# A change to a kernel

A Trainium2 kernel in raw Bass. Each change is traced through the code before it is run; then its result is given, and at the end why.

## The inputs

From the reference program:

~~~python
kernel_name = 'mk_seq_postln_d1_jaxref_r8_74b03e'
~~~

The reference program's inputs, by name, type and shape:

~~~text
L0_attn_x: float32 [8, 1024, 128]
L0_attn_Wq: float32 [128, 128]
L0_attn_bq: float32 [128]
L0_attn_Wk1: float32 [128, 128]
L0_attn_bk1: float32 [128]
L0_attn_Wk2: float32 [128, 128]
L0_attn_bk2: float32 [128]
L0_attn_Wv1: float32 [128, 128]
L0_attn_bv1: float32 [128]
L0_attn_Wv2: float32 [128, 128]
L0_attn_bv2: float32 [128]
L0_attn_g1: float32 [16]
L0_attn_g2: float32 [16]
L0_attn_g3: float32 [16]
L0_attn_g4: float32 [16]
L0_attn_ln_g: float32 [128]
L0_attn_ln_b: float32 [128]
L0_attn_Wo: float32 [128, 128]
L0_attn_bo: float32 [128]
L0_ffn_router_w: float32 [8, 128]
L0_ffn_router_b: float32 [8]
L0_ffn_w1: float32 [8, 128, 512]
L0_ffn_b1: float32 [8, 512]
L0_ffn_w2: float32 [8, 512, 128]
L0_ffn_b2: float32 [8, 128]
L0_ffn_gamma: float32 [128]
L0_ffn_beta: float32 [128]
~~~

## The kernel

This version passes the check below.

~~~python
from contextlib import ExitStack
import concourse.bass as bass
from concourse import mybir
BATCHES, SEQ, C, HEADS, FF = 8, 1024, 128, 16, 512
HEAD = C // HEADS
EPS = 1e-5
TILE = 128
SEQ_TILES = SEQ // TILE
TILES = 4
GROUP = TILES * TILE
SEQ_GROUPS = SEQ // GROUP
GROUPS = BATCHES * SEQ_GROUPS
FCH = FF // 128
XW = C + 2
EARLY = 5
def build(nc, x, Wq, bq, Wk1, bk1, Wk2, bk2, Wv1, bv1, Wv2, bv2, g1, g2, g3, g4, ln_g, ln_b, Wo, bo,
          w1, b1, w2, b2, gamma, beta, out):
    f32 = mybir.dt.float32
    f32r = mybir.dt.float32r
    ALU = mybir.AluOpType
    ACT = mybir.ActivationFunctionType
    x_v = x.rearrange("b (p t) c -> b p t c", t=SEQ_TILES)
    out_v = out.rearrange("b (p t) c -> b p t c", t=SEQ_TILES)
    ctx = ExitStack()
    with ctx:
        def sb(name, shape, dt=f32):
            return ctx.enter_context(nc.sbuf_tensor(name, shape, dt))
        def bank(name):
            return ctx.enter_context(nc.psum_tensor(name, [128, 512], f32))
        def sem(name):
            return ctx.enter_context(nc.semaphore(name))
        ident = sb("ident", [128, 128])
        ones = sb("ones", [128, 128])
        center = sb("center", [128, 2, 128])
        spread64 = sb("spread64", [128, 128], f32r)
        head_mask = sb("head_mask", [128, 128])
        w_raw = sb("w_raw", [128, 6, 128])
        AqT = sb("AqT", [128, XW])
        A_kv = sb("A_kv", [128, 5, 128])
        WoT = sb("WoT", [128, 128])
        Wog = sb("Wog", [128, 128])
        bv_rows = sb("bv_rows", [128, 2, 128])
        nbv_rows = sb("nbv_rows", [128, 2, 128])
        vec_rows = sb("vec_rows", [3, 128])
        late_rows = sb("late_rows", [6, 128])
        g_row = sb("g_row", [1, 4, HEADS])
        scale_row = sb("scale_row", [1, 128])
        cols = sb("cols", [128, 9])
        g_rows = sb("g_rows", [128, 4, HEADS])
        gmask = sb("gmask", [128, 4, 128])
        lnb_wide = sb("lnb_wide", [128, 128])
        bo_rows = sb("bo_rows", [128, 128])
        u_rows = sb("u_rows", [128, 128])
        w1_sb = sb("w1_sb", [128, FF])
        w1_hi = sb("w1_hi", [128, FF], f32r)
        w1_lo = sb("w1_lo", [128, FF], f32r)
        w2_sb = sb("w2_sb", [128, FCH, C])
        b2_rows = sb("b2_rows", [128, C])
        gamma_rows = sb("gamma_rows", [128, C])
        beta_rows = sb("beta_rows", [128, C])
        eps_col = sb("eps_col", [128, 1])
        warm = sb("warm", [128, 1])
        minus = sb("minus", [128, TILES])
        X = sb("X", [128, BATCHES, SEQ_TILES, XW])
        G_sb = sb("G_sb", [128, BATCHES, XW])
        E_sb = sb("E_sb", [128, 2, 128])
        V_sb = sb("V_sb", [128, 2, 128])
        S_sb = sb("S_sb", [128, 2, 128])
        gv = sb("gv", [128, 2, 128])
        T_sb = sb("T_sb", [128, 2, 128])
        S12 = sb("S12", [128, 128])
        S12g = sb("S12g", [128, 2, 128])
        M_half = sb("M_half", [128, 128])
        M_sb = sb("M_sb", [128, 128])
        PT_sb = sb("PT_sb", [128, XW])
        PQ_hi = sb("PQ_hi", [128, 512], f32r)
        PQ_lo = sb("PQ_lo", [128, 256], f32r)
        xT_hi = sb("xT_hi", [128, GROUP], f32r)
        xT_lo = sb("xT_lo", [128, GROUP], f32r)
        z_sq = sb("z_sq", [128, TILES, C])
        z_sum = sb("z_sum", [128, TILES])
        xu = [sb(f"xu{i}", [128, TILES, C]) for i in range(2)]
        std1 = sb("std1", [128, TILES])
        rstd1 = sb("rstd1", [128, TILES])
        st2 = sb("st2", [128, TILES // 2, 6])
        std2 = sb("std2", [128, TILES])
        rstd2 = sb("rstd2", [128, TILES])
        x1 = sb("x1", [128, TILES, C])
        x1T_hi = sb("x1T_hi", [128, GROUP], f32r)
        x1T_lo = sb("x1T_lo", [128, GROUP], f32r)
        x1b2 = [sb(f"x1b2{i}", [128, TILES, C]) for i in range(2)]
        x1beta = [sb(f"x1beta{i}", [128, TILES, C]) for i in range(2)]
        hT = sb("hT", [128, FCH, GROUP])
        st3 = sb("st3", [128, TILES // 2, 6])
        std3 = sb("std3", [128, TILES])
        rstd3 = sb("rstd3", [128, TILES])
        y2n = sb("y2n", [128, TILES, C])
        y2g = sb("y2g", [128, TILES, C])
        y3 = [sb(f"y3{i}", [128, TILES, C]) for i in range(2)]
        st4 = sb("st4", [128, TILES // 2, 6])
        std4 = sb("std4", [128, TILES])
        rstd4 = sb("rstd4", [128, TILES])
        mr4 = sb("mr4", [128, TILES])
        nb4 = sb("nb4", [128, TILES])
        res = [sb(f"res{i}", [128, TILES, C]) for i in range(2)]
        turn_ps = bank("turn_ps")
        z_ps = [bank("z_ps0"), bank("z_ps1")]
        up_ps = [bank("up_ps0"), bank("up_ps1"), bank("up_ps2")]
        down_ps = bank("down_ps")
        prep_ps = bank("prep_ps")
        last_ps = [down_ps[:, 0:2 * C], prep_ps[:, 0:2 * C]]
        vec_ps = z_ps[0][:, 0:67]
        late_ps = z_ps[1][:, 128:134]
        u_ps = z_ps[0][:, 128:256]
        zw_ps = z_ps[1][:, 0:128]
        kv_ps = z_ps[1][:, :].rearrange("p (j c) -> p j c", c=128)
        kv_loaded = sem("kv_loaded")
        bv_loaded = sem("bv_loaded")
        vec_loaded = sem("vec_loaded")
        vec_turned = sem("vec_turned")
        late_loaded = sem("late_loaded")
        late_turned = sem("late_turned")
        late_ready = sem("late_ready")
        PQfix_out = sem("PQfix_out")
        cols_ready = sem("cols_ready")
        bo_loaded = sem("bo_loaded")
        qo_loaded = sem("qo_loaded")
        ffn_rows = sem("ffn_rows")
        x_loaded = [sem(f"x_loaded{b}") for b in range(BATCHES)]
        res_free = [sem("res_free0"), sem("res_free1")]
        const_set = sem("const_set")
        consts = sem("consts")
        kv_turned = sem("kv_turned")
        o_turned = sem("o_turned")
        lnb_ready = sem("lnb_ready")
        WoT_ready = sem("WoT_ready")
        center_ready = sem("center_ready")
        A_ready = sem("A_ready")
        u_done = sem("u_done")
        zw_done = sem("zw_done")
        zw_ready = sem("zw_ready")
        nbv_ready = sem("nbv_ready")
        masks_ready = sem("masks_ready")
        AqT_ready = sem("AqT_ready")
        u_ready = sem("u_ready")
        gram_done = sem("gram_done")
        ev_done = sem("ev_done")
        s_done = sem("s_done")
        pt_done = sem("pt_done")
        p_done = sem("p_done")
        xT_done = sem("xT_done")
        z_done = sem("z_done")
        x1T_done = sem("x1T_done")
        up_done = sem("up_done")
        down_done = sem("down_done")
        G_out = sem("G_out")
        PT_out = sem("PT_out")
        PQhi_out = sem("PQhi_out")
        xThi_out = sem("xThi_out")
        sq_out = sem("sq_out")
        std1_out = sem("std1_out")
        std2_out = sem("std2_out")
        std3_out = sem("std3_out")
        std4_out = sem("std4_out")
        x1hi_out = sem("x1hi_out")
        relu_out = sem("relu_out")
        EV_out = sem("EV_out")
        S_out = sem("S_out")
        w1_split = sem("w1_split")
        x1lo_out = sem("x1lo_out")
        xTlo_out = sem("xTlo_out")
        PQlo_out = sem("PQlo_out")
        r1_out = sem("r1_out")
        y1_out = sem("y1_out")
        st2_out = sem("st2_out")
        r2_out = sem("r2_out")
        x1_out = sem("x1_out")
        y2_out = sem("y2_out")
        st3_out = sem("st3_out")
        r3_out = sem("r3_out")
        y2n_out = sem("y2n_out")
        st4_out = sem("st4_out")
        r4_out = sem("r4_out")
        mr4_out = sem("mr4_out")
        nb4_out = sem("nb4_out")
        res_out = sem("res_out")
        end_y2 = sem("end_y2")
        end_st3 = sem("end_st3")
        end_std3 = sem("end_std3")
        end_r3 = sem("end_r3")
        end_y2n = sem("end_y2n")
        end_y2g = [sem("end_y2g0"), sem("end_y2g1")]
        end_y3 = [sem("end_y30"), sem("end_y31")]
        end_st4 = sem("end_st4")
        end_std4 = sem("end_std4")
        end_r4 = sem("end_r4")
        end_res = sem("end_res")
        xu_out = sem("xu_out")
        m_step = sem("m_step")
        M_out = sem("M_out")
        x1b2_out = sem("x1b2_out")
        x1beta_out = sem("x1beta_out")
        y2g_out = sem("y2g_out")
        y3_out = sem("y3_out")
        def wait(eng, s, value):
            if isinstance(value, int) and value <= 0:
                return
            eng.wait_ge(s, value)
        def two(stats, k):
            return stats[:, :, k:6:3]
        def pairs(t, i):
            return t[:, 2 * i:2 * i + 2, :].rearrange("p t c -> p c t")
        def y1_tile(t):
            return z_ps[t // 2][:, t % 2 * 256 + C:t % 2 * 256 + 256]
        def y1_pairs(i):
            return z_ps[i][:, :].rearrange("p (t c) -> p c t", c=2 * C)[:, C:2 * C, :]
        def y2_tile(t):
            return down_ps[:, t * C:(t + 1) * C]
        def y2_pairs(i):
            return down_ps[:, 2 * i * C:(2 * i + 2) * C].rearrange("p (t c) -> p c t", c=C)
        def y2_last(h, t):
            return last_ps[h][:, t * C:(t + 1) * C]
        def row(v):
            return v.rearrange("(o c) -> o c", o=1)
        def spread(v):
            return v.rearrange("(o c) -> o c", o=1).to_broadcast([128, C])
        def gram_bank(b):
            return {1: up_ps[2], 2: up_ps[0], 3: up_ps[1], 4: up_ps[0]}.get(b, prep_ps)
        def ev_bank(b):
            return up_ps[2] if b == 1 else prep_ps
        def rows(t, n=TILES):
            return t.unsqueeze(1).to_broadcast([128, n, 128])
        def head_cols():
            return head_mask[:, :].rearrange("p (h j) -> p h j", j=HEAD).unsqueeze(1).to_broadcast([128, 4, HEADS, HEAD])
        def half_y3(eng, h):
            two_tiles, own = slice(2 * h, 2 * h + 2), (GROUPS - 1) % 2
            eng.wait_ge(end_y2n, h + 1)
            eng.tensor_tensor(y2g[:, two_tiles, :], y2n[:, two_tiles, :], rows(gamma_rows[:, :], 2), ALU.mult).then_inc(end_y2g[h], 1)
            eng.wait_ge(end_y2g[h], 1)
            eng.wait_ge(x1beta_out, GROUPS)
            eng.tensor_tensor(y3[own][:, two_tiles, :], y2g[:, two_tiles, :], x1beta[own][:, two_tiles, :], ALU.add).then_inc(end_y3[h], 1)
        def s_out(dve, b):
            wait(dve, EV_out, b + 1)
            wait(dve, s_done, b + 1)
            for j in range(2):
                last = dve.scalar_tensor_tensor(out=S_sb[:, j, :], in0=V_sb[:, 1 - j, :],
                                                scalar=cols[:, j:j + 1],
                                                in1=prep_ps[:, j * 128:(j + 1) * 128],
                                                op0=ALU.mult, op1=ALU.add)
            last.then_inc(S_out, 1)
        def prepare(eng, b):
            eng.wait_ge(EV_out, b + 1)
            wait(eng, pt_done, b)
            eng.wait_ge(masks_ready, 1)
            k = b * 4
            eng.tensor_tensor(gv[:, :, :], V_sb[:, :, :], gmask[:, 0:2, :], ALU.mult).then_inc(m_step, 1)
            if b == 0:
                s_out(eng, 0)
            eng.wait_ge(S_out, b + 1)
            eng.tensor_tensor(S12[:, :], S_sb[:, 0, :], S_sb[:, 1, :], ALU.mult).then_inc(m_step, 1)
            wait(eng, m_step, k + 2)
            eng.tensor_tensor(T_sb[:, :, :], S_sb[:, :, :], gv[:, :, :], ALU.mult).then_inc(m_step, 1)
            eng.tensor_tensor(S12g[:, :, :], rows(S12[:, :], 2), gmask[:, 2:4, :], ALU.mult).then_inc(m_step, 1)
            wait(eng, m_step, k + 4)
            eng.tensor_tensor(M_half[:, :], T_sb[:, 0, :], T_sb[:, 1, :], ALU.add).then_inc(M_out, 1)
            wait(eng, M_out, b * 2 + 1)
            eng.tensor_tensor(M_sb[:, :], M_half[:, :], S12g[:, 0, :], ALU.add).then_inc(M_out, 1)
        class Step:
            def __init__(self, n):
                self.n, self.s = n, n % 2
                def has(k):
                    return 0 <= n + k < GROUPS
                self.cur, self.prev, self.prev2 = has(0), has(-1), has(-2)
                self.last = n == GROUPS - 1
                self.nxt, self.nxt2 = has(1), has(2)
                self.prep = n == -1 or (n != 0 and n % 2 == 0 and has(2))
                self.ready = 1 if n == 0 else self.prepared() if self.prep and n != -1 else None
                self.gram = n % 2 == 1 and has(3) and self.seq(3) >= EARLY
            def prepared(self):
                return self.n + 2 if self.n < 0 else self.seq(2)
            def seq(self, k):
                return (self.n + k) // SEQ_GROUPS
        def run_steps(body):
            for n in range(-2, GROUPS):
                body(Step(n))
        VECTORS = 16 * (4 + 3)
        LATE_VECTORS = 16 * 3
        FFN_ROWS = 16 * 5
        block = ctx.enter_context(nc.Block())
        @block.sync
        def _(sp):
            def load_x(b):
                sp.dma_start(X[:, b, :, 0:C], x_v[b, :, :, :]).then_inc(x_loaded[b], 16)
            for g in range(SEQ_GROUPS):
                sp.sem_inc(res_free[g], 16)
            load_x(0)
            for i, w in enumerate((Wk1, Wk2)):
                sp.dma_start(w_raw[:, 2 + i, :], w[:, :]).then_inc(kv_loaded, 16)
            for b in range(1, BATCHES):
                load_x(b)
            def store(b):
                for g in range(1 if b == BATCHES - 1 else SEQ_GROUPS):
                    wait(sp, res_out, b * SEQ_GROUPS + (g + 1))
                    sp.dma_start(out_v[b, :, g * TILES:(g + 1) * TILES, :], res[g][:, :, :]).then_inc(res_free[g], 16)
            for b in range(BATCHES):
                store(b)
            for h in range(2):
                t = TILES + 2 * h
                sp.wait_ge(end_res, h + 1)
                sp.dma_start(out_v[BATCHES - 1, :, t:t + 2, :], res[1][:, 2 * h:2 * h + 2, :]).then_inc(res_free[1], 16)
            sp.wait_ge(res_free[0], 16 * (BATCHES + 1))
            sp.wait_ge(res_free[1], 16 * (BATCHES + 2))
        @block.gpsimd
        def _(pool):
            pool.memset(ident[:, :], 0.0).then_inc(const_set, 1)
            pool.memset(head_mask[:, :], 1.0).then_inc(const_set, 1)
            pool.wait_ge(const_set, 1)
            pool.affine_select(out=ident[:, :], in_=ident[:, :], compare_op=ALU.not_equal, fill=1.0, base=0,
                               pattern=[[-1, 128]], channel_multiplier=1).then_inc(consts, 1)
            pool.memset(X[:, :, :, C:C + 1], 1.0)
            pool.memset(X[:, :, :, C + 1:XW], 0.0)
            pool.memset(ones[:, :], 1.0)
            pool.memset(center[:, 0, :], -1.0 / C)
            pool.memset(eps_col[:, :], EPS)
            pool.memset(minus[:, :], -1.0)
            pool.memset(scale_row[:, :], 1.0 / (SEQ * SEQ))
            pool.memset(AqT[:, C + 1:XW], 0.0).then_inc(consts, 1)
            pool.wait_ge(const_set, 2)
            blocks = head_mask[:, :].rearrange("p (h j) -> p h j", j=HEAD)
            pool.affine_select(out=blocks, in_=blocks, compare_op=ALU.is_ge, fill=0.0, base=0,
                               pattern=[[-HEAD, HEADS], [0, HEAD]], channel_multiplier=1).then_inc(const_set, 1)
            pool.wait_ge(const_set, 3)
            pool.affine_select(out=blocks, in_=blocks, compare_op=ALU.is_ge, fill=0.0, base=HEAD - 1,
                               pattern=[[HEAD, HEADS], [0, HEAD]], channel_multiplier=-1).then_inc(const_set, 1)
            for i, w in enumerate((Wo, Wq)):
                pool.dma_start(w_raw[:, 4 + i, :], w[:, :]).then_inc(qo_loaded, 16)
            for i, v in enumerate((ln_g, ln_b)):
                pool.dma_start(late_rows[i:i + 1, :], row(v)).then_inc(late_loaded, 16)
            pool.dma_start(late_rows[2:6, :], b1[0, :].rearrange("(k c) -> k c", c=128)).then_inc(late_loaded, 16)
            pool.dma_start(bo_rows[:, :], spread(bo)).then_inc(bo_loaded, 16)
            for dst, v in ((b2_rows, b2[0, :]), (beta_rows, beta), (gamma_rows, gamma)):
                pool.dma_start(dst[:, :], spread(v)).then_inc(ffn_rows, 16)
            pool.dma_start(w1_sb[:, :], w1[0, :, :]).then_inc(ffn_rows, 16)
            pool.dma_start(w2_sb[:, :, :], w2[0, :, :].rearrange("(k p) c -> p k c", p=128)).then_inc(ffn_rows, 16)
            pool.wait_ge(const_set, 4)
            pool.wait_ge(cols_ready, 1)
            pool.tensor_tensor(gmask[:, :, :].rearrange("p i (h j) -> p i h j", j=HEAD),
                               g_rows[:, :, :].unsqueeze(3).to_broadcast([128, 4, HEADS, HEAD]),
                               head_cols(), ALU.mult).then_inc(masks_ready, 1)
            def result_bias(m):
                wait(pool, r4_out, m + 1)
                wait(pool, res_out, m)
                pool.tensor_tensor(mr4[:, :].rearrange("p (i t) -> p i t", t=2), two(st4, 1),
                                   rstd4[:, :].rearrange("p (i t) -> p i t", t=2), ALU.mult).then_inc(mr4_out, 1)
                wait(pool, mr4_out, m + 1)
                pool.tensor_tensor(nb4[:, :], mr4[:, :], minus[:, :], ALU.mult).then_inc(nb4_out, 1)
            def body(st):
                n, s = st.n, st.s
                if st.prep and st.n >= 0:
                    prepare(pool, st.prepared())
                    if st.prev2:
                        result_bias(n - 2)
                if st.prev and not st.last:
                    wait(pool, y2n_out, n)
                    pool.tensor_tensor(y2g[:, :, :], y2n[:, :, :], rows(gamma_rows[:, :]), ALU.mult).then_inc(y2g_out, 1)
                    wait(pool, y2g_out, n)
                    wait(pool, x1beta_out, n)
                    wait(pool, res_out, n - 2)
                    pool.tensor_tensor(y3[(s - 1) % 2][:, :, :], y2g[:, :, :], x1beta[(s - 1) % 2][:, :, :], ALU.add).then_inc(y3_out, 1)
                if st.prev2 and not st.prep:
                    result_bias(n - 2)
                if st.nxt2:
                    m = n + 2
                    b, g = st.seq(2), s
                    pool.wait_ge(x_loaded[b], 16)
                    if st.n == -2:
                        pool.wait_ge(u_ready, 1)
                    wait(pool, y1_out, m - 1)
                    pool.tensor_tensor(xu[s % 2][:, :, :], X[:, b, g * TILES:(g + 1) * TILES, 0:C],
                                       rows(u_rows[:, :]), ALU.add).then_inc(xu_out, 1)
                if st.n == -1:
                    prepare(pool, 1)
                if st.nxt:
                    m = n + 1
                    wait(pool, x1_out, m + 1)
                    if st.n == -1:
                        pool.wait_ge(ffn_rows, FFN_ROWS)
                    wait(pool, y2_out, m - 1)
                    pool.tensor_tensor(x1b2[(s + 1) % 2][:, :, :], x1[:, :, :], rows(b2_rows[:, :]), ALU.add).then_inc(x1b2_out, 1)
                    wait(pool, y3_out, m - 1)
                    pool.tensor_tensor(x1beta[(s + 1) % 2][:, :, :], x1[:, :, :], rows(beta_rows[:, :]), ALU.add).then_inc(x1beta_out, 1)
            run_steps(body)
            half_y3(pool, 0)
        @block.scalar
        def _(act):
            for i, w in enumerate((Wv1, Wv2)):
                act.dma_start(w_raw[:, i, :], w[:, :]).then_inc(kv_loaded, 16)
            for i, v in enumerate((bk1, bk2, bq)):
                act.dma_start(vec_rows[i:i + 1, :], row(v)).then_inc(vec_loaded, 16)
            for i, g in enumerate((g1, g3, g4, g2)):
                act.dma_start(g_row[:, i, :], row(g)).then_inc(vec_loaded, 16)
            for i, v in enumerate((bv1, bv2)):
                act.dma_start(bv_rows[:, i, :], spread(v)).then_inc(bv_loaded, 16)
            act.wait_ge(consts, 2)
            act.activation(warm[:, :], eps_col[:, :], ACT.Sqrt)
            act.activation(spread64[:, :], ones[:, :], ACT.Copy, scale=1.0 / 64)
            def less_bv():
                act.wait_ge(bv_loaded, 16 * 2)
                act.activation(nbv_rows[:, 0, :], bv_rows[:, 1, :], ACT.Copy, scale=float(SEQ))
                act.activation(nbv_rows[:, 1, :], bv_rows[:, 0, :], ACT.Copy, scale=float(SEQ)).then_inc(nbv_ready, 1)
            def output_weights():
                act.wait_ge(consts, 2)
                act.wait_ge(late_ready, 1)
                act.activation(lnb_wide[:, :], ones[:, :], ACT.Copy, scale=cols[:, 4:5]).then_inc(lnb_ready, 1)
                act.wait_ge(o_turned, 1)
                act.activation(WoT[:, :], down_ps[:, 0:128], ACT.Copy).then_inc(WoT_ready, 1)
                act.activation(Wog[:, :], down_ps[:, 0:128], ACT.Copy, scale=cols[:, 3:4]).then_inc(WoT_ready, 1)
                act.wait_ge(zw_done, 1)
                act.activation(center[:, 1, :], zw_ps, ACT.Copy).then_inc(zw_ready, 1)
            def std(src, dst, done, scale):
                act.activation(dst[:, :], src, ACT.Sqrt, bias=eps_col[:, :], scale=scale).then_inc(done, 1)
            def squares(m):
                wait(act, r1_out, m)
                for t in range(TILES):
                    if t % 2 == 0:
                        wait(act, z_done, m * 2 + (t // 2 + 1))
                    act.activation(z_sq[:, t, :], z_ps[t // 2][:, t % 2 * 256:t % 2 * 256 + C], ACT.Square,
                                   accum_out=z_sum[:, t:t + 1]).then_inc(sq_out, 1)
                wait(act, sq_out, m * TILES + TILES)
                std(z_sum[:, :], std1, std1_out, 1.0 / C)
            def PT_copy(b):
                wait(act, pt_done, b + 1)
                wait(act, p_done, b)
                act.activation(PT_sb[:, :], prep_ps[:, 0:XW], ACT.Copy).then_inc(PT_out, 1)
            def PQ_upper(b):
                wait(act, p_done, b + 1)
                wait(act, z_done, b * (SEQ_GROUPS * 2))
                act.activation(PQ_hi[:, :], prep_ps[:, :], ACT.Copy).then_inc(PQhi_out, 1)
            def result(m, buf, q):
                wait(act, nb4_out, m + 1)
                wait(act, res_free[buf], 16 * (q + 1))
                for t in range(TILES):
                    last = act.activation(res[buf][:, t, :], y3[buf][:, t, :], ACT.Identity,
                                          scale=rstd4[:, t:t + 1], bias=nb4[:, t:t + 1])
                last.then_inc(res_out, 1)
            def xT_upper(m):
                wait(act, xT_done, m + 1)
                wait(act, z_done, m * 2)
                wait(act, xTlo_out, m)
                act.activation(xT_hi[:, :], turn_ps[:, :], ACT.Copy).then_inc(xThi_out, 1)
            def gram_out(b):
                wait(act, gram_done, b + 1)
                act.activation(G_sb[:, b, :], gram_bank(b)[:, 0:XW], ACT.Copy).then_inc(G_out, 1)
            def relu(st, k):
                n = st.n
                wait(act, up_done, n * FCH + (k + 1))
                act.activation(hT[:, k, :], up_ps[k % len(up_ps)][:, :], ACT.Relu, bias=cols[:, 5 + k:6 + k]).then_inc(relu_out, 1)
            def body(st):
                n, s = st.n, st.s
                if st.n == -2:
                    gram_out(0)
                    less_bv()
                    xT_upper(0)
                    output_weights()
                    gram_out(1)
                if st.prev:
                    wait(act, st3_out, n)
                    std(two(st3, 2), std3, std3_out, 1.0 / C)
                if st.nxt:
                    squares(n + 1)
                if st.cur:
                    if st.n == 0:
                        act.wait_ge(ffn_rows, FFN_ROWS)
                    relu(st, 0)
                    relu(st, 1)
                    relu(st, 2)
                    relu(st, 3)
                if st.nxt2 and st.n >= 0:
                    xT_upper(n + 2)
                if st.n == -1:
                    xT_upper(1)
                    gram_out(2)
                    gram_out(3)
                if st.nxt:
                    wait(act, st2_out, n + 2)
                    wait(act, r2_out, n + 1)
                    std(two(st2, 2), std2, std2_out, 1.0 / C)
                if st.prev2:
                    wait(act, st4_out, n - 1)
                    std(two(st4, 2), std4, std4_out, 1.0 / C)
                if st.prep:
                    PT_copy(st.prepared())
                if st.ready is not None:
                    PQ_upper(st.ready)
                if st.prev2:
                    result(n - 2, s % 2, st.seq(-2))
                if st.nxt:
                    m = n + 1
                    wait(act, x1T_done, m + 1)
                    wait(act, up_done, m * FCH)
                    wait(act, x1lo_out, m)
                    act.activation(x1T_hi[:, :], turn_ps[:, :], ACT.Copy).then_inc(x1hi_out, 1)
                if st.n == -1:
                    gram_out(4)
                if st.gram:
                    gram_out(st.seq(3))
            run_steps(body)
            def half_std(stats, dst, h, ready, done):
                act.wait_ge(ready, h + 1)
                act.activation(dst[:, 2 * h:2 * h + 2], stats[:, h, 2:6:3], ACT.Sqrt,
                               bias=eps_col[:, :], scale=1.0 / C).then_inc(done, 1)
            half_std(st3, std3, 0, end_st3, end_std3)
            act.wait_ge(st4_out, GROUPS - 1)
            std(two(st4, 2), std4, std4_out, 1.0 / C)
            half_std(st3, std3, 1, end_st3, end_std3)
            result(GROUPS - 2, GROUPS % 2, BATCHES - 1)
            half_std(st4, std4, 0, end_st4, end_std4)
            half_std(st4, std4, 1, end_st4, end_std4)
        @block.vector
        def _(dve):
            dve.wait_ge(consts, 2)
            dve.tensor_tensor(center[:, 0, :], center[:, 0, :], ident[:, :], ALU.add).then_inc(center_ready, 1)
            dve.wait_ge(kv_turned, 1)
            dve.tensor_tensor(A_kv[:, 0:2, :], kv_ps[:, 0:2, :], rows(ident[:, :], 2), ALU.add)
            dve.tensor_tensor(A_kv[:, 2, :], kv_ps[:, 0, :], ident[:, :], ALU.add)
            dve.tensor_tensor(A_kv[:, 3:5, :], kv_ps[:, 2:4, :], rows(ident[:, :], 2), ALU.add).then_inc(A_ready, 1)
            dve.wait_ge(vec_turned, 1)
            dve.tensor_copy(g_rows[:, :, :].rearrange("p i h -> p (i h)"), vec_ps[:, 3:67])
            dve.tensor_copy(cols[:, 0:3], vec_ps[:, 0:3]).then_inc(cols_ready, 1)
            def factors():
                dve.wait_ge(cols_ready, 1)
                dve.tensor_copy(AqT[:, C:C + 1], cols[:, 2:3])
                dve.wait_ge(late_turned, 1)
                dve.tensor_copy(cols[:, 3:9], late_ps).then_inc(late_ready, 1)
                dve.wait_ge(qo_loaded, 16 * 2)
                dve.tensor_tensor(AqT[:, 0:C], w_raw[:, 5, :], ident[:, :], ALU.add).then_inc(AqT_ready, 1)
            def u_row():
                dve.wait_ge(u_done, 1)
                dve.wait_ge(bo_loaded, 16)
                dve.tensor_tensor(u_rows[:, :], u_ps, bo_rows[:, :], ALU.add).then_inc(u_ready, 1)
            def stats(of_pair, st, done):
                for i in range(TILES // 2):
                    last = dve.bn_stats(st[:, i, :], of_pair(i))
                last.then_inc(done, 1)
            def normalize(dst, of_tile, st, rstd, done):
                for t in range(TILES):
                    last = dve.tensor_scalar(dst[:, t, :], of_tile(t), st[:, t // 2, 3 * (t % 2) + 1:3 * (t % 2) + 2],
                                             rstd[:, t:t + 1], ALU.subtract, ALU.mult)
                last.then_inc(done, 1)
            def split_w1():
                dve.wait_ge(ffn_rows, FFN_ROWS)
                dve.tensor_copy(w1_hi[:, :], w1_sb[:, :]).then_inc(w1_split, 1)
                dve.wait_ge(w1_split, 1)
                dve.tensor_tensor(w1_lo[:, :], w1_sb[:, :], w1_hi[:, :].bitcast(f32), ALU.subtract).then_inc(w1_split, 1)
            def xT_rest(m):
                wait(dve, xThi_out, m + 1)
                dve.tensor_tensor(xT_lo[:, :], turn_ps[:, :], xT_hi[:, :].bitcast(f32), ALU.subtract).then_inc(xTlo_out, 1)
            def PQ_rest(b):
                wait(dve, PQhi_out, b + 1)
                dve.tensor_tensor(PQ_lo[:, :], prep_ps[:, 0:256], PQ_hi[:, 0:256].bitcast(f32), ALU.subtract).then_inc(PQlo_out, 1)
                dve.tensor_tensor(PQ_hi[64:128, 256:512], prep_ps[64:128, 256:512],
                                  PQ_hi[64:128, 256:512].bitcast(f32), ALU.subtract).then_inc(PQfix_out, 1)
            def y3_stats(m, buf):
                wait(dve, y3_out, m + 1)
                wait(dve, mr4_out, m)
                stats(lambda i: pairs(y3[buf], i), st4, st4_out)
            def result_factors(m):
                wait(dve, std4_out, m + 1)
                wait(dve, res_out, m)
                dve.reciprocal(rstd4[:, :], std4[:, :]).then_inc(r4_out, 1)
            def result_bias_here(m):
                dve.wait_ge(r4_out, m + 1)
                dve.scalar_tensor_tensor(out=nb4[:, :].rearrange("p (i t) -> p i t", t=2), in0=two(st4, 1), scalar=-1.0,
                                         in1=rstd4[:, :].rearrange("p (i t) -> p i t", t=2),
                                         op0=ALU.mult, op1=ALU.mult).then_inc(nb4_out, 1)
            def add_y2(n, s):
                wait(dve, down_done, n + 1)
                wait(dve, x1b2_out, n + 1)
                dve.tensor_tensor(down_ps[:, :].rearrange("p (t c) -> p t c", c=C), down_ps[:, :].rearrange("p (t c) -> p t c", c=C),
                                  x1b2[s % 2][:, :, :], ALU.add).then_inc(y2_out, 1)
            def body(st):
                n, s = st.n, st.s
                if st.prev:
                    wait(dve, std3_out, n)
                    dve.reciprocal(rstd3[:, :], std3[:, :]).then_inc(r3_out, 1)
                    wait(dve, r3_out, n)
                    wait(dve, y2g_out, n - 1)
                    normalize(y2n, y2_tile, st3, rstd3, y2n_out)
                if st.prep:
                    b = st.prepared()
                    wait(dve, ev_done, b + 1)
                    wait(dve, s_done, b)
                    wait(dve, M_out, b * 2)
                    if b == 0:
                        dve.wait_ge(bv_loaded, 16 * 2)
                    dve.scalar_tensor_tensor(out=E_sb[:, :, :].rearrange("p j c -> p (j c)"),
                                             in0=bv_rows[:, 0:2, :].rearrange("p j c -> p (j c)"),
                                             scalar=G_sb[:, b, C:C + 1], in1=ev_bank(b)[:, 0:256],
                                             op0=ALU.mult, op1=ALU.add)
                    if b == 0:
                        dve.wait_ge(nbv_ready, 1)
                    dve.tensor_tensor(V_sb[:, :, :].rearrange("p j c -> p (j c)"), ev_bank(b)[:, 256:512],
                                      nbv_rows[:, :, :].rearrange("p j c -> p (j c)"), ALU.add).then_inc(EV_out, 1)
                if st.n == -2:
                    factors()
                if st.prev2:
                    y3_stats(n - 2, s % 2)
                if st.n == -1:
                    split_w1()
                if st.prep and st.n != -2:
                    s_out(dve, st.prepared())
                if st.n == -2:
                    prepare(dve, 0)
                    u_row()
                    xT_rest(0)
                    PQ_rest(0)
                if st.nxt:
                    m = n + 1
                    wait(dve, std1_out, m + 1)
                    dve.reciprocal(rstd1[:, :], std1[:, :]).then_inc(r1_out, 1)
                    wait(dve, r1_out, m + 1)
                    wait(dve, xu_out, m + 1)
                    for t in range(TILES):
                        last = dve.scalar_tensor_tensor(out=y1_tile(t), in0=y1_tile(t),
                                                        scalar=rstd1[:, t:t + 1], in1=xu[(s + 1) % 2][:, t, :],
                                                        op0=ALU.mult, op1=ALU.add)
                    last.then_inc(y1_out, 1)
                    wait(dve, y1_out, m + 1)
                    stats(y1_pairs, st2, st2_out)
                if st.nxt2 and st.n >= -1:
                    xT_rest(n + 2)
                if st.nxt:
                    m = n + 1
                    wait(dve, std2_out, m + 1)
                    dve.reciprocal(rstd2[:, :], std2[:, :]).then_inc(r2_out, 1)
                if st.prev2:
                    result_factors(n - 2)
                if st.nxt:
                    m = n + 1
                    wait(dve, r2_out, m + 1)
                    wait(dve, x1T_done, m)
                    wait(dve, x1beta_out, m)
                    normalize(x1, y1_tile, st2, rstd2, x1_out)
                if st.last:
                    wait(dve, y2n_out, n)
                    dve.tensor_tensor(y2g[:, :, :], y2n[:, :, :], rows(gamma_rows[:, :]), ALU.mult).then_inc(y2g_out, 1)
                    wait(dve, y2g_out, n)
                    wait(dve, res_out, n - 2)
                    dve.tensor_tensor(y3[(s - 1) % 2][:, :, :], y2g[:, :, :], x1beta[(s - 1) % 2][:, :, :], ALU.add).then_inc(y3_out, 1)
                if st.ready is not None and st.n >= 0:
                    PQ_rest(st.ready)
                if st.cur and st.nxt2:
                    add_y2(n, s)
                if st.cur and st.nxt2:
                    wait(dve, y2_out, n + 1)
                    stats(y2_pairs, st3, st3_out)
                if st.nxt:
                    m = n + 1
                    wait(dve, x1hi_out, m + 1)
                    wait(dve, up_done, m * FCH)
                    dve.tensor_tensor(x1T_lo[:, :], turn_ps[:, :], x1T_hi[:, :].bitcast(f32), ALU.subtract).then_inc(x1lo_out, 1)
                if st.cur and not st.nxt2 and not st.last:
                    add_y2(n, s)
                if st.cur and not st.nxt2 and not st.last:
                    wait(dve, y2_out, n + 1)
                    stats(y2_pairs, st3, st3_out)
            run_steps(body)
            half = [slice(0, 2), slice(2, 4)]
            own = (GROUPS - 1) % 2
            def half_y2(h):
                dve.wait_ge(down_done, GROUPS + h)
                dve.wait_ge(x1b2_out, GROUPS)
                own_ps = last_ps[h].rearrange("p (t c) -> p t c", c=C)
                dve.tensor_tensor(own_ps, own_ps,
                                  x1b2[own][:, half[h], :], ALU.add).then_inc(end_y2, 1)
                dve.wait_ge(end_y2, h + 1)
                dve.bn_stats(st3[:, h, :], last_ps[h].rearrange("p (t c) -> p c t", c=C)).then_inc(end_st3, 1)
            def half_y2n(h):
                dve.wait_ge(end_std3, h + 1)
                dve.reciprocal(rstd3[:, half[h]], std3[:, half[h]]).then_inc(end_r3, 1)
                dve.wait_ge(end_r3, h + 1)
                half_normalize(y2n, lambda t: y2_last(h, t % 2), st3, rstd3, h, end_y2n)
            def half_normalize(dst, of_tile, st, rstd, h, done):
                for t in range(2 * h, 2 * h + 2):
                    last = dve.tensor_scalar(dst[:, t, :], of_tile(t), st[:, h, 3 * (t % 2) + 1:3 * (t % 2) + 2],
                                             rstd[:, t:t + 1], ALU.subtract, ALU.mult)
                last.then_inc(done, 1)
            def half_st4(h):
                dve.wait_ge(end_y3[h], 1)
                dve.wait_ge(nb4_out, GROUPS - 1)
                dve.bn_stats(st4[:, h, :], pairs(y3[own], h)).then_inc(end_st4, 1)
            def half_res(h):
                dve.wait_ge(end_std4, h + 1)
                dve.wait_ge(res_out, GROUPS - 1)
                dve.reciprocal(rstd4[:, half[h]], std4[:, half[h]]).then_inc(end_r4, 1)
                dve.wait_ge(end_r4, h + 1)
                dve.wait_ge(res_free[own], 16 * BATCHES)
                half_normalize(res[own], lambda t: y3[own][:, t, :], st4, rstd4, h, end_res)
            half_y2(0)
            y3_stats(GROUPS - 2, 1 - own)
            half_y2(1)
            result_factors(GROUPS - 2)
            result_bias_here(GROUPS - 2)
            half_y2n(0)
            half_y2n(1)
            half_y3(dve, 1)
            half_st4(0)
            half_st4(1)
            half_res(0)
            half_res(1)
        @block.tensor
        def _(pe):
            def mm(o, lhsT, rhs, start=True, stop=True):
                return pe.matmul(o, lhsT, rhs, start=start, stop=stop)
            def keep_warm(times):
                for _ in range(times):
                    mm(down_ps[:, 0:128], ident[:, :], ident[:, :])
            def turn_kv():
                pe.wait_ge(kv_loaded, 16 * 4)
                for i in range(4):
                    last = pe.transpose(kv_ps[:, i, :], w_raw[:, i, :], ident[:, :])
                last.then_inc(kv_turned, 1)
            def turn_o():
                pe.wait_ge(qo_loaded, 16 * 2)
                pe.transpose(down_ps[:, 0:128], w_raw[:, 4, :], ident[:, :]).then_inc(o_turned, 1)
            def turn_vectors():
                pe.wait_ge(vec_loaded, VECTORS)
                pe.transpose(vec_ps[:, 0:3], vec_rows[:, :], ident[0:3, 0:3])
                mm(vec_ps[:, 3:67], scale_row[:, :], g_row[:, :, :].rearrange("p i h -> p (i h)")).then_inc(vec_turned, 1)
            def turn_late():
                pe.wait_ge(late_loaded, LATE_VECTORS)
                pe.transpose(late_ps, late_rows[:, :], ident[0:6, 0:6]).then_inc(late_turned, 1)
            def output_rows():
                pe.wait_ge(lnb_ready, 1)
                pe.wait_ge(WoT_ready, 2)
                mm(u_ps, lnb_wide[:, :], WoT[:, :]).then_inc(u_done, 1)
                pe.wait_ge(center_ready, 1)
                mm(zw_ps, center[:, 0, :], Wog[:, :]).then_inc(zw_done, 1)
            def gram(b, tiles):
                pe.wait_ge(x_loaded[b], 16)
                if b == 4:
                    pe.wait_ge(G_out, 3)
                if b >= EARLY:
                    pe.wait_ge(PQfix_out, b)
                for t in tiles:
                    last = mm(gram_bank(b)[:, 0:XW], X[:, b, t, 0:C], X[:, b, t, :],
                              start=(t == 0), stop=(t == SEQ_TILES - 1))
                if tiles[-1] == SEQ_TILES - 1:
                    last.then_inc(gram_done, 1)
            def up(n, k):
                if n == 0:
                    pe.wait_ge(w1_split, 2)
                    pe.wait_ge(G_out, EARLY)
                wait(pe, x1hi_out, n + 1)
                if k >= len(up_ps):
                    wait(pe, relu_out, n * FCH + (k - len(up_ps) + 1))
                part = slice(k * 128, (k + 1) * 128)
                mm(up_ps[k % len(up_ps)][:, :], w1_hi[:, part], x1T_hi[:, :], start=True, stop=False)
                mm(up_ps[k % len(up_ps)][:, :], w1_lo[:, part], x1T_hi[:, :], start=False, stop=False)
                wait(pe, x1lo_out, n + 1)
                mm(up_ps[k % len(up_ps)][:, :], w1_hi[:, part], x1T_lo[:, :], start=False, stop=True).then_inc(up_done, 1)
            def gram_av(b):
                wait(pe, G_out, b + 1)
                mm(ev_bank(b)[:, 0:256], G_sb[:, b, 0:C], A_kv[:, 0:2, :].rearrange("p j c -> p (j c)"))
                mm(ev_bank(b)[:, 256:512], G_sb[:, b, C:C + 1].to_broadcast([128, 128]),
                   A_kv[:, 1:3, :].rearrange("p j c -> p (j c)")).then_inc(ev_done, 1)
            def attention_matrix(b):
                wait(pe, M_out, (b + 1) * 2)
                pe.wait_ge(AqT_ready, 1)
                mm(prep_ps[:, 0:XW], M_sb[:, :], AqT[:, :], start=True, stop=False)
                mm(prep_ps[:, C:C + 1], S12g[:, 1, :], ones[:, 0:1], start=False, stop=True).then_inc(pt_done, 1)
            def centered(b):
                if b == 0:
                    pe.wait_ge(zw_ready, 1)
                wait(pe, PT_out, b + 1)
                both = center[:, :, :].rearrange("p j c -> p (j c)")
                mm(prep_ps[:, 0:256], PT_sb[:, 0:C], both)
                mm(prep_ps[:, 256:512], PT_sb[:, C:C + 1].to_broadcast([128, 128]), both).then_inc(p_done, 1)
            def ak_e(b):
                wait(pe, EV_out, b + 1)
                for j in range(2):
                    last = mm(prep_ps[:, j * 128:(j + 1) * 128], A_kv[:, 3 + j, :], E_sb[:, j, :])
                last.then_inc(s_done, 1)
            def turn_x1(m, more):
                wait(pe, x1_out, m + 1)
                wait(pe, xTlo_out, m + 2 if more else m + 1)
                for t in range(TILES):
                    last = pe.transpose(turn_ps[:, t * TILE:(t + 1) * TILE], x1[:, t, :], ident[:, :])
                last.then_inc(x1T_done, 1)
            def product(m, b, middle=None):
                wait(pe, PQhi_out, b + 1)
                wait(pe, x1_out, m)
                wait(pe, xTlo_out, m + 1)
                for t in range(TILES):
                    o = z_ps[t // 2][:, t % 2 * 256:t % 2 * 256 + 256]
                    part = slice(t * TILE, (t + 1) * TILE)
                    mm(o, xT_hi[:, part], PQ_hi[:, 0:256], start=True, stop=False)
                    mm(o, xT_lo[:, part], PQ_hi[:, 0:256], start=False, stop=False)
                    wait(pe, PQlo_out, b + 1)
                    mm(o, xT_hi[:, part], PQ_lo[:, :], start=False, stop=False)
                    wait(pe, PQfix_out, b + 1)
                    last = mm(o, spread64[:, :], PQ_hi[:, 256:512], start=False, stop=True)
                    if t % 2 == 1:
                        last.then_inc(z_done, 1)
                    if t == 1 and middle is not None:
                        middle()
            def turn_x(m):
                b, g = m // SEQ_GROUPS, m % SEQ_GROUPS
                pe.wait_ge(x_loaded[b], 16)
                wait(pe, x1lo_out, m - 1)
                for t in range(TILES):
                    last = pe.transpose(turn_ps[:, t * TILE:(t + 1) * TILE], X[:, b, g * TILES + t, 0:C], ident[:, :])
                last.then_inc(xT_done, 1)
            def body(st):
                n, s = st.n, st.s
                if st.n == -2:
                    pe.wait_ge(consts, 1)
                    keep_warm(10)
                    pe.wait_ge(consts, 2)
                    gram(0, range(0, 4))
                    turn_kv()
                    gram(0, range(4, SEQ_TILES))
                    turn_vectors()
                    pe.wait_ge(A_ready, 1)
                    gram_av(0)
                    turn_x(0)
                    turn_o()
                    turn_late()
                    ak_e(0)
                    output_rows()
                    gram(1, range(SEQ_TILES))
                    attention_matrix(0)
                    centered(0)
                    return
                if st.n == -1:
                    gram_av(1)
                    gram(2, range(0, 3))
                    product(0, 0, lambda: ak_e(1))
                    turn_x(1)
                    gram(2, range(3, SEQ_TILES))
                    gram(3, range(SEQ_TILES))
                    attention_matrix(1)
                    gram(4, range(0, 4))
                    centered(1)
                    turn_x1(0, True)
                    gram(4, range(4, SEQ_TILES))
                    return
                if st.nxt:
                    product(n + 1, st.seq(1), (lambda: gram_av(st.prepared())) if st.prep else None)
                if st.cur:
                    up(n, 0)
                if st.prep:
                    ak_e(st.prepared())
                if st.cur:
                    up(n, 1)
                    up(n, 2)
                    up(n, 3)
                if st.nxt2:
                    turn_x(n + 2)
                if st.cur:
                    wait(pe, y2n_out, n)
                    for t in range(TILES):
                        to = last_ps[t // 2][:, t % 2 * C:(t % 2 + 1) * C] if st.last else down_ps[:, t * C:(t + 1) * C]
                        if t == 3 and st.nxt and not st.nxt2:
                            turn_x1(n + 1, False)
                        if t == 2 and st.prep:
                            attention_matrix(st.prepared())
                        for k in range(FCH):
                            if t == 2 and k == 2 and st.prep:
                                centered(st.prepared())
                            if t == 0:
                                wait(pe, relu_out, n * FCH + (k + 1))
                            last = mm(to, hT[:, k, t * TILE:(t + 1) * TILE], w2_sb[:, k, :],
                                      start=(k == 0), stop=(k == FCH - 1))
                        if t == 1 and st.last:
                            last.then_inc(down_done, 1)
                    last.then_inc(down_done, 1)
                if st.gram:
                    gram(st.seq(3), range(0, SEQ_TILES // 2))
                    turn_x1(n + 1, True)
                    gram(st.seq(3), range(SEQ_TILES // 2, SEQ_TILES))
                elif st.nxt and st.nxt2:
                    turn_x1(n + 1, True)
            run_steps(body)
_ATTN = ['x', 'Wq', 'bq', 'Wk1', 'bk1', 'Wk2', 'bk2', 'Wv1', 'bv1', 'Wv2', 'bv2', 'g1', 'g2', 'g3', 'g4',
         'ln_g', 'ln_b', 'Wo', 'bo']
_FFN = ['w1', 'b1', 'w2', 'b2', 'gamma', 'beta']
_INS = ['L0_attn_' + n for n in _ATTN] + ['L0_ffn_' + n for n in _FFN]
def kernel(**inputs):
    import numpy as _np
    import concourse.bacc as _bacc
    from concourse import mybir as _mybir
    from concourse.bass_utils import run_bass_kernel_spmd as _run
    nc = _bacc.Bacc("TRN2", target_bir_lowering=False, num_devices=1)
    arrays, args = {}, []
    for name in _INS:
        a = _np.ascontiguousarray(inputs[name])
        arrays[f"in_{name}"] = a
        args.append(nc.dram_tensor(f"in_{name}", a.shape, _mybir.dt.from_np(a.dtype), kind="ExternalInput").ap())
    out = nc.dram_tensor("out_0", (BATCHES, SEQ, C), _mybir.dt.float32, kind="ExternalOutput").ap()
    build(nc, *args, out)
    r = _run(nc, [arrays], core_ids=[0])
    return r.results[0]["out_0"]
~~~

## The check

Each version is built for the chip and then run in the instruction-level simulator with its race detector on. The run must end, and the outputs must be finite and agree with the reference within bounds. A version can fail by a data race, a semaphore race, a deadlock, NaN or inf, wrong values, a read of memory that it has not written, or a refusal by the build. The simulator fills memory that was never written with NaN and refuses most reads of bytes that still belong to an earlier tile. The race detector takes semaphore waits and drains, with what follows from them, as order. Queue order serves between TensorE's matmuls and transposes, except in the row-tile case below; on another engine it does not order a compute instruction's write after an earlier compute instruction's read, whatever the distance. It also counts as data races, when nothing orders them, two engines on one PSUM bank and 32-partition quadrant, reads included; two matmuls from different row tiles of one tiling mode into one bank and quadrant; and two Pool instructions in which different Q7 cores both read or both write the same 16 partitions, the cores being counted from each operand's start partition. A wait on an engine's compute instruction covers its earlier compute instructions. Most reads of SBUF or PSUM bytes last written under another tensor's name are refused, padding included.

## Change 1, to the kernel above

~~~diff
--- before.py
+++ after.py
@@ -164,6 +164,7 @@
         std4_out = sem("std4_out")
         x1hi_out = sem("x1hi_out")
         relu_out = sem("relu_out")
+        E_out = sem("E_out")
         EV_out = sem("EV_out")
         S_out = sem("S_out")
         w1_split = sem("w1_split")
@@ -596,7 +597,7 @@
                     dve.scalar_tensor_tensor(out=E_sb[:, :, :].rearrange("p j c -> p (j c)"),
                                              in0=bv_rows[:, 0:2, :].rearrange("p j c -> p (j c)"),
                                              scalar=G_sb[:, b, C:C + 1], in1=ev_bank(b)[:, 0:256],
-                                             op0=ALU.mult, op1=ALU.add)
+                                             op0=ALU.mult, op1=ALU.add).then_inc(E_out, 1)
                     if b == 0:
                         dve.wait_ge(nbv_ready, 1)
                     dve.tensor_tensor(V_sb[:, :, :].rearrange("p j c -> p (j c)"), ev_bank(b)[:, 256:512],
@@ -777,7 +778,7 @@
                 mm(prep_ps[:, 0:256], PT_sb[:, 0:C], both)
                 mm(prep_ps[:, 256:512], PT_sb[:, C:C + 1].to_broadcast([128, 128]), both).then_inc(p_done, 1)
             def ak_e(b):
-                wait(pe, EV_out, b + 1)
+                wait(pe, E_out, b + 1)
                 for j in range(2):
                     last = mm(prep_ps[:, j * 128:(j + 1) * 128], A_kv[:, 3 + j, :], E_sb[:, j, :])
                 last.then_inc(s_done, 1)
~~~

### Trace

1. The diff has three hunks.
 - Hunk 1 adds a semaphore `E_out`.
 - Hunk 2 puts `.then_inc(E_out, 1)` on the `scalar_tensor_tensor` that writes `E_sb` from `ev_bank(b)[:, 0:256]`, `bv_rows` and `G_sb`.
 - Hunk 3 makes `ak_e(b)` wait for `E_out` at b + 1 instead of `EV_out`. `ak_e` reads `E_sb` and `A_kv[:, 3:5]`, and writes `prep_ps[:, 0:256]`.

2. Semaphore budget: the kernel holds roughly a hundred semaphores, and the Trainium skill's overview gives 256 per NeuronCore. One more fits. A compute increment of 1 is legal.

3. Count of `E_out`: the incrementing line runs once per prep step. Those are n = -2 (b=0), n = -1 (b=1), n = 2 (b=2), n = 4 (b=3), up to n = 12 (b=7). `st.prep` at n = 14 needs has(2), that is 16 < 16, which is false. This gives eight increments from one engine, and waits for 1..8 in the same order. Each wait can be met only by its own increment, so the count closes without a hang or an ambiguous increment.

4. Does `ak_e` still see a finished `E_sb`? The increment sits on the producing instruction, and the wait for b + 1 covers it. The read of `E_sb` is ordered. The overwrite in the next batch waits for `s_done` at b, so that direction is held as well.

5. What did the old wait cover? `EV_out` is incremented by the following Vector instruction: `dve.tensor_tensor(V_sb..., ev_bank(b)[:, 256:512], nbv_rows..., ALU.add).then_inc(EV_out, 1)`. It reads columns 256:512 of `ev_bank(b)`. With `E_out`, `ak_e` no longer waits for that read.

6. Banks: `ev_bank(b)` returns `up_ps[2]` only for b == 1, else `prep_ps`. `ak_e` always writes `prep_ps[:, 0:256]`. A bank is [128, 512] fp32, 2 KiB per partition. For b = 0, the Vector read of columns 256:512 and the TensorE write of columns 0:256 lie in one bank, over all four quadrants. The columns are disjoint, but the PSUM page of the Trainium skill says that two engines on one bank and quadrant collide even at disjoint columns.

7. Is there another order for b = 0? The TensorE sequence is `gram_av(0)`, `turn_x(0)`, `turn_o()`, `turn_late()`, `ak_e(0)`. Between the evaluation matmuls and `ak_e`, it waits on `x_loaded[0]`, `qo_loaded` at 32 and `late_loaded` at 48, all raised by DMAs. `turn_x(0)` waits on `x1lo_out` at -1, which is skipped. None follows from the V read. On the Vector side, the E instruction is followed by `dve.wait_ge(nbv_ready, 1)` and then the V instruction. `nbv_ready` comes from `less_bv` on ScalarE, which is no wait for TensorE. So `E_out` = 1 can release `ak_e(0)` while V has not begun or is still reading `prep_ps`. Nothing orders the pair in either direction, since V does not wait on `s_done` at 1.

8. Batch 1: `ev_bank(1)` is `up_ps[2]`, and the V read touches that bank, not `prep_ps`. `ak_e(1)` writes `prep_ps`, last read by `PQ_rest(0)` on Vector. That instruction is queued before the E instruction of n = -1, and a wait on E covers earlier Vector instructions. This case closes.

9. Batch 2, at n = 2: `product(3, 1, gram_av(2))` runs, then `up(2, 0)`, then `ak_e(2)`. After `gram_av(2)`, `up(2, 0)` waits on `x1hi_out` 3 and `x1lo_out` 3, both produced at step 1, before the E and V instructions of step 2. The second half of `product` waits on `PQlo_out` 2, also older. So V for b = 2 is again unordered with `ak_e(2)`, on `prep_ps`. Batches 3 to 7 follow the same pattern.

10. Later users of V: `prepare` and `s_out` still wait on `EV_out` at b + 1, so `V_sb` is complete there. `attention_matrix` waits on `M_out`, which follows from V. Only `ak_e` lost cover. The values would likely be right, since the columns are disjoint, so a value fault is not what appears first.

11. Forecast: no cycle or build fault emerges from the added semaphore. The first fault expected is the pair in batch 0, the Vector read of `prep_ps[:, 256:512]` against the TensorE write of `prep_ps[:, 0:256]`. No wait orders it on any schedule, and it counts as a bank-conflict data race.

Verdict before the run: it fails with a data race (chance of passing: 3 in 100).

### Result

The version failed with a data race.

~~~text
PsumBankConflict: PSUM bank conflict (core 0): PE WRITE(prep_ps) and the earlier DVE READ(prep_ps) both use PSUM bank 7, partitions 0-31, and nothing orders them: the earlier instruction is DVE instruction #8 and engine PE is only synchronized with DVE instructions through #7.
Prior Instruction I-1210 : DVE TensorTensor wait:S[nbv_ready]>=1 out=[dt.float32@V_sb_set:[[256, 128], [1, 256]]] in=[dt.float32@prep_ps_set+256:[[512, 128], [1, 256]], dt.float32@nbv_rows_set:[[256, 128], [1, 256]]] op=AluOpType.add  update:S[EV_out]++1
Current Instruction I-2134 :  PE Matmult wait:S[E_out]>=1 out=[dt.float32@prep_ps_set:[[512, 128], [1, 128]]] in=[dt.float32@E_sb_set:[[256, 128], [1, 128]], dt.float32@A_kv_set+384:[[640, 128], [1, 128]]] start_tensor_calc=True stop_tensor_calc=True tile_size=(128, 128) tile_position=(0, 0) 
~~~

## Why change 1 failed

Another version passed the same check. Against the failing version:

~~~diff
--- before.py
+++ after.py
@@ -164,7 +164,6 @@
         std4_out = sem("std4_out")
         x1hi_out = sem("x1hi_out")
         relu_out = sem("relu_out")
-        E_out = sem("E_out")
         EV_out = sem("EV_out")
         S_out = sem("S_out")
         w1_split = sem("w1_split")
@@ -597,7 +596,7 @@
                     dve.scalar_tensor_tensor(out=E_sb[:, :, :].rearrange("p j c -> p (j c)"),
                                              in0=bv_rows[:, 0:2, :].rearrange("p j c -> p (j c)"),
                                              scalar=G_sb[:, b, C:C + 1], in1=ev_bank(b)[:, 0:256],
-                                             op0=ALU.mult, op1=ALU.add).then_inc(E_out, 1)
+                                             op0=ALU.mult, op1=ALU.add)
                     if b == 0:
                         dve.wait_ge(nbv_ready, 1)
                     dve.tensor_tensor(V_sb[:, :, :].rearrange("p j c -> p (j c)"), ev_bank(b)[:, 256:512],
@@ -778,7 +777,7 @@
                 mm(prep_ps[:, 0:256], PT_sb[:, 0:C], both)
                 mm(prep_ps[:, 256:512], PT_sb[:, C:C + 1].to_broadcast([128, 128]), both).then_inc(p_done, 1)
             def ak_e(b):
-                wait(pe, E_out, b + 1)
+                wait(pe, EV_out, b + 1)
                 for j in range(2):
                     last = mm(prep_ps[:, j * 128:(j + 1) * 128], A_kv[:, 3 + j, :], E_sb[:, j, :])
                 last.then_inc(s_done, 1)
@@ -850,10 +849,11 @@
                     product(n + 1, st.seq(1), (lambda: gram_av(st.prepared())) if st.prep else None)
                 if st.cur:
                     up(n, 0)
+                if st.cur:
+                    up(n, 1)
                 if st.prep:
                     ak_e(st.prepared())
                 if st.cur:
-                    up(n, 1)
                     up(n, 2)
                     up(n, 3)
                 if st.nxt2:
~~~

`ak_e(0)` writes `prep_ps[:, j * 128:(j + 1) * 128]`, columns 0 to 255. The Vector add that makes `V_sb` reads `ev_bank(b)[:, 256:512]`, and for b = 0 `gram_bank` and `ev_bank` give `prep_ps`, so both use one bank.

The failing version put `.then_inc(E_out, 1)` on the instruction before that add and let `ak_e` wait on `E_out`. In the message, I-2134 waits for `E_out` at 1 and is ordered only through Vector instruction #7; the add is #8, I-1210, itself held by `nbv_ready`. The add does not wait on `s_done` for batch 0, and TensorE's other waits between `gram_av(0)` and `ak_e(0)` are on DMAs, so nothing orders the pair.

The restored `wait(pe, EV_out, b + 1)` cures it: `EV_out` is raised by the add itself, and also covers the earlier `E_sb` write. Removing the `E_out` increment and its declaration is cleanup. The passing version also moves `up(n, 1)` before `ak_e`; that call runs only under `st.cur`, which is false at n = -2, so the move does not touch the batch 0 pair.

The deciding rule, one bank and 32-partition quadrant for two engines even at disjoint columns, is in the check, the message and the Trainium skill's PSUM page. By that page, a chip would be harmed where the two overlap in time: a collision error and mostly wrong data for the reader. Not run.

The trace in hindsight. The forecast was right. Step 7 decided it: `E_out` at 1 "can release `ak_e(0)` while V has not begun or is still reading `prep_ps`", which is the pair in the message. Step 3's eight increments recount correctly (n = -2, -1, 2, 4, 6, 8, 10, 12).

Step 10 is false for a chip: "The values would likely be right, since the columns are disjoint". The PSUM page measured mostly wrong data for a colliding reader, disjoint columns included.

The result settles the batch 0 pair. Step 9's same pattern for batches 2 to 7 follows from the code, but the message names only the first pair; the passing version does not have it, since `ak_e` waits on `EV_out` there.

To carry over. When a TensorE wait is moved to an earlier Vector instruction's semaphore, check every later Vector access, up to and including the instruction that raised the old semaphore, to the PSUM bank and quadrant that the matmul writes, even at disjoint columns, since the old wait covered those too.
